# A change to a kernel

A Trainium2 kernel in raw Bass. Each change is traced through the code before it is run; then its result is given, and at the end why.

## The inputs

The reference program's inputs, by name, type and shape:

~~~text
L0_attn_x: float32 [1, 4096, 256]
L0_attn_in_proj_w: float32 [256, 512]
L0_attn_in_proj_b: float32 [512]
L0_attn_conv_w: float32 [256, 1, 3]
L0_attn_conv_b: float32 [256]
L0_attn_logit_a: float32 [256]
L0_attn_ssm_b: float32 [256]
L0_attn_ssm_c: float32 [256]
L0_attn_ssm_d: float32 [256]
L0_attn_out_proj_w: float32 [256, 256]
L0_attn_out_proj_b: float32 [256]
L0_attn_ln_w: float32 [256]
L0_attn_ln_b: float32 [256]
L0_ffn_W1: float32 [256, 1024]
L0_ffn_b1: float32 [1024]
L0_ffn_W2: float32 [1024, 256]
L0_ffn_b2: float32 [256]
L1_attn_w_qkv: float32 [768, 256]
L1_attn_w_out: float32 [256, 256]
L1_attn_b_out: float32 [256]
L1_ffn_slot_query: float32 [1, 16, 256]
L1_ffn_d_Wq: float32 [256, 256]
L1_ffn_d_Wk: float32 [256, 256]
L1_ffn_d_Wv: float32 [256, 256]
L1_ffn_d_Wo: float32 [256, 256]
L1_ffn_d_bq: float32 [256]
L1_ffn_d_bk: float32 [256]
L1_ffn_d_bv: float32 [256]
L1_ffn_d_bo: float32 [256]
L1_ffn_c_Wq: float32 [256, 256]
L1_ffn_c_Wk: float32 [256, 256]
L1_ffn_c_Wv: float32 [256, 256]
L1_ffn_c_Wo: float32 [256, 256]
L1_ffn_c_bq: float32 [256]
L1_ffn_c_bk: float32 [256]
L1_ffn_c_bv: float32 [256]
L1_ffn_c_bo: float32 [256]
L1_ffn_e_ln_g: float32 [16, 256]
L1_ffn_e_ln_b: float32 [16, 256]
L1_ffn_e_W1: float32 [16, 256, 1024]
L1_ffn_e_b1: float32 [16, 1024]
L1_ffn_e_Wg: float32 [16, 256, 1024]
L1_ffn_e_bg: float32 [16, 1024]
L1_ffn_e_W2: float32 [16, 1024, 256]
L1_ffn_e_b2: float32 [16, 256]
~~~

## The kernel

This version passes the check below. Parts that the changes do not touch are left out, as marked.

~~~python
import numpy as np
import concourse.bass as bass
from concourse import mybir
from contextlib import ExitStack
f32 = mybir.dt.float32
bf16 = mybir.dt.bfloat16
ALU = mybir.AluOpType
ACT = mybir.ActivationFunctionType
AX = mybir.AxisListType
ds = bass.ds
P = 128
T = 4096
D = 256
KD = D // P
TILES = T // P
CH = 512
NCH = T // CH
TPC = CH // P
F = 1024
KF = F // P
H = 16
HD = D // H
E = 16
PAIRS = H * E
EPS = 1e-5
SCALE = HD ** -0.5
# ... lines 27 to 45 left out
STATS = 5
class Steps:
    def __init__(self, engine, sem, base=0):
        self.engine, self.sem, self.at = engine, sem, base
    def add(self, instruction):
        instruction.then_inc(self.sem, 1)
        self.at = self.at + 1
    def wait(self):
        self.engine.wait_ge(self.sem, self.at)
# ... lines 55 to 57 left out
        self.at = self.at + 1
# ... lines 59 to 77 left out
def build(nc, A, out, stop=99):
    with ExitStack() as ctx:
        program(nc, A, out, ctx, stop)
def program(nc, A, out, ctx, stop):
    taken = set()
    def sb(name, shape, dt=f32, stack=ctx):
        name += "_again" * (name in taken)
        taken.add(name)
        return stack.enter_context(nc.sbuf_tensor(name, shape, dt))
    sems = {}
    def sem(name):
        if name not in sems:
            sems[name] = ctx.enter_context(nc.semaphore(name))
        return sems[name]
    X = sb("X", [P, TILES, D])
    mv = sb("mv", [P, TILES, 2])
    st6 = sb("st6", [P, TPC, 6])
    mv4 = sb("mv4", [P, TPC, 2])
    sd = sb("sd", [P, TILES])
    rstd = sb("rstd", [P, TILES])
    eps = sb("eps", [P, 1])
    ident = sb("ident", [P, P])
    identb = sb("identb", [P, P], bf16)
# ... lines 101 to 113 left out
    ps = ctx.enter_context(nc.psum_tensor("ps", [P, 8, CH], f32))
    front = [0, 0]
    def norm_tiles(dst, chunk, src=None, m=None, r=None):
        src, m, r = src or X, m or mv, r or rstd
        for t in range(TPC):
            k = chunk * TPC + t
            last = nc.vector.tensor_scalar(dst[:, t:t + 1, :], src[:, ds(k, 1), :], m[:, ds(k, 1), 0:1],
                                           r[:, ds(k, 1)], ALU.subtract, ALU.mult)
        return last
# ... lines 123 to 127 left out
    def stats(dve, steps, chunk, src=None, m=None):
        src, m = src or X, m or mv
        steps.wait_alone()
        for t in range(TPC):
            i = nc.vector.bn_stats(st6[:, t, :], src[:, ds(chunk * TPC + t, 1), :])
        steps.add(i)
        steps.wait_alone()
        for t in range(TPC):
            i = nc.vector.bn_aggr(mv4[:, t, :], st6[:, t, :])
        steps.add(i)
        steps.wait()
        steps.add(nc.vector.tensor_scalar(m[:, ds(chunk * TPC, TPC), :], mv4[:, :, :], 1.0, None, ALU.mult))
    def root(m=None):
        nc.scalar.activation(sd[:, :], (m or mv)[:, :, 1], ACT.Sqrt, bias=eps[:, :]).then_inc(sem("sd_ready"), 1)
    def reciprocal_of_root(dve, nth, dst=None):
# ... lines 143 to 166 stand in the diff
                             (W["lnw"], A["ln_w"].partition_broadcast(P)), (W["lnb"], A["ln_b"].partition_broadcast(P)),
                             (mask, A["c_mask"]), (slotsel, A["c_slot"]), (pick, A["c_pick"]), (cols, A["cols"]),
                             (rows16, A["rows16"]), (eb, A["eb"]), (bo_half, A["c_bo"].partition_broadcast(P)),
                             ]
                    later += [(dW[n], A[n].rearrange("(k p) f -> p k f", p=P)) for n in SLOT_W]
                    for dst, src in later:
                        sp.dma_start(dst[...], src).then_inc(sem("later_loaded"), 16)
                    sp.wait_ge(sem("later_loaded"), 16 * len(later))
# ... lines 175 to 186 stand in the diff
                            act.wait_ge(sem("down_done"), b8 + n + 1)
# ... lines 188 to 200 stand in the diff
                    pe.wait_ge(sem("nT_ready"), base + n)
                    transposes(nbuf[:, par]).then_inc(sem("transposed"), 1)
                def chunk(n, par):
                    pe.wait_ge(sem("nT_ready"), base + n + 1)
                    for f in range(KF):
                        pe.wait_ge(sem("relu_done"), (b8 + n) * KF + f + 1)
                        for k in range(KD):
                            i = nc.tensor.matmul(ps[:, 2 + f % 4, :], w1[:, k, f * P:(f + 1) * P], nT[:, par, k, :],
                                                 start=(k == 0), stop=(k == KD - 1))
                        i.then_inc(sem("up_done"), 1)
                    turn(n + 1, 1 - par)
                    pe.wait_ge(sem("relu_done"), (b8 + n + 1) * KF + 4)
                    pe.wait_ge(sem("x_updated"), b8 + n)
                    for t in range(TPC):
                        for f in range(KF):
                            i = nc.tensor.matmul(ps[:, 6 + t // 2, (t % 2) * D:(t % 2 + 1) * D],
                                                 hT[:, f, t * P:(t + 1) * P], w2[:, f, :],
# ... lines 218 to 255 stand in the diff
                    nc.vector.scalar_tensor_tensor(xc, ps[:, 6:8, :].rearrange("p b (t d) -> p (b t) d", d=D),
                                                   0.5, xc, ALU.mult, ALU.add).then_inc(sem("x_updated"), 1)
# ... lines 258 to 264 stand in the diff
    def scan_layer(W):
# ... lines 266 to 327 stand in the diff
                            for k in range(KD):
                                i = nc.tensor.matmul(ps[:, 2 + c, :], win[:, k, c * P:(c + 1) * P], nT[:, par, k, :],
# ... lines 330 to 446 stand in the diff
        with ExitStack() as s3:
            ring = sb("ring", [P, RING, 4 * F], stack=s3)
            nbuf = sb("s_nbuf", [P, 2, TPC, D], stack=s3)
            nT = sb("s_nT", [P, 2, KD, CH], stack=s3)
            zs = sb("zs", [P, KD, PAIRS], stack=s3)
            rsum = sb("rsum", [P, 2], stack=s3)
            pool_pairs(inst, n8, first, ring, nbuf, nT, zs, rsum)
            xq = sb("xq", [P, KD, PAIRS], stack=s3)
# ... lines 455 to 457 left out
            cross(inst, n8, nbuf, nT, xq, xb, xm)
# ... lines 459 to 472 left out
    def pool_pairs(inst, n8, first, ring, nbuf, nT, zs, rsum):
        ring_of[0] = ring
        base, nbase = front
        front[0] += NCH + 1
        front[1] += 2 * NCH + 3
        with ExitStack() as s4:
# ... lines 479 to 488 left out
            with nc.Block() as block:
                @block.sync
                def _(sp):
                    unit_loads(sp, inst, range(RING))
                @block.scalar
                def _(act):
# ... lines 495 to 499 left out
                    def chunk(n, par):
                        turned(n + 1, 1 - par)
                        act.wait_ge(sem("pool_scored"), n8 + n + 1)
                        nc.scalar.activation(scores[:, :, ds(n * CH, CH)], ps[:, 2 + 2 * par:4 + 2 * par, :],
                                             ACT.Copy).then_inc(sem("scores_saved"), 1)
# ... lines 505 to 508 left out
                    def weigh(n, par):
                        act.wait_ge(sem("prob_turned"), inst * (NCH + 1) + n)
                        for c in range(2):
                            i = nc.scalar.activation(prob[:, par, c, :], scores[:, c, ds((n % NCH) * CH, CH)], ACT.Exp,
                                                     bias=nb[:, c:c + 1], scale=SCALE, accum_out=sums[:, c, ds(n % NCH, 1)])
# ... lines 514 to 520 left out
                def _(pe):
# ... lines 522 to 542 left out
                    def turn(n, par):
                        pe.wait_ge(sem("normed"), nbase + n + 1)
                        pe.wait_ge(sem("nT_ready"), base + n)
                        transposes(nbuf[:, par]).then_inc(sem("transposed"), 1)
# ... lines 547 to 566 left out
                    def pool(n, par):
                        pe.wait_ge(sem("probT_ready"), inst * (NCH + 1) + n + 1)
                        pe.wait_ge(sem("normed"), nbase + NCH + 2 + n + 1)
# ... lines 570 to 586 left out
                def _(dve):
                    s = Steps(dve, sem("pool_start"), inst * 5)
                    if first:
                        f = Steps(dve, sem("fold_step"))
# ... lines 591 to 595 left out
                        f.wait()
                        for k in range(KD):
                            i = nc.vector.tensor_tensor(qb[:, k, :].rearrange("p (h s) -> p h s", h=H),
                                                        sqT[:, k, None, :].to_broadcast([P, H, E]),
                                                        mask[:, k, :, None].to_broadcast([P, H, E]), ALU.mult)
                        i.then_inc(sem("fold_dve"), 1)
                        dve.wait_ge(sem("fold_pe"), 3)
# ... lines 603 to 609 stand in the diff
                        dve.wait_ge(sem("transposed"), base + n + 1)
                        norm_tiles(nbuf[:, par], (n + 2) % NCH).then_inc(sem("normed"), 1)
                        dve.wait_ge(sem("scores_saved"), n8 + n + 1)
                        nc.vector.tensor_reduce(mx8[:, :, ds(n, 1)], scores[:, :, ds(n * CH, CH)], AX.X, ALU.max).then_inc(sem("chunk_max"), 1)
                    with dve.Fori(0, NCH // 2) as i:
                        chunk(2 * i, 0)
                        chunk(2 * i + 1, 1)
                    dve.wait_ge(sem("chunk_max"), n8 + NCH)
                    s.add(nc.vector.tensor_reduce(mx[:, :], mx8[:, :, :], AX.X, ALU.max))
                    s.wait()
                    s.add(nc.vector.tensor_tensor(mx[:, :], mx[:, :], pool_c[:, :], ALU.add))
                    s.wait()
                    s.add(nc.vector.tensor_tensor(nb[:, :], pool_c[:, :], mx[:, :], ALU.subtract))
                    s.wait()
                    nc.vector.tensor_scalar(nb[:, :], nb[:, :], SCALE, None, ALU.mult).then_inc(sem("shift_ready"), 1)
                    dve.wait_ge(sem("transposed"), base + NCH + 1)
                    norm_tiles(nbuf[:, 0], 0).then_inc(sem("normed"), 1)
# ... lines 627 to 629 left out
                    def pool(n, par):
                        dve.wait_ge(sem("pooled"), n8 + n)
                        norm_tiles(nbuf[:, 1 - par], (n + 1) % NCH).then_inc(sem("normed"), 1)
# ... lines 633 to 639 left out
                    s.wait()
# ... lines 641 to 643 left out
    def experts(inst, ring, zs, rsum, xq, xb, xm):
        W = dW
        with ExitStack() as s5:
# ... lines 647 to 653 left out
            hT = sb("e_hT", [P, KD, 32], stack=s5)
# ... lines 655 to 659 left out
            oT = sb("e_oT", [P, KD, E], stack=s5)
# ... lines 661 to 663 left out
            with nc.Block() as block:
                @block.sync
                def _(sp):
                    unit_loads(sp, inst, range(RING, UNITS))
                    sp.wait_ge(sem("y_rows"), inst + 1)
                    sp.dma_start(y16[:, :], ys[0:P:32, :].rearrange("j (g d) -> j g d", g=GROUPS)).then_inc(sem("y_loaded"), 16)
                @block.scalar
                def _(act):
# ... lines 672 to 837 left out
        base, nbase = front
# ... lines 839 to 858 left out
                    def _(sp):
                        ov = out.rearrange("a (n p) d -> (a p) n d", p=P)
                        for n in range(NCH):
                            sp.wait_ge(sem("xx_updated"), n8 + n + 1)
                            sp.dma_start(ov[:, n * TPC:(n + 1) * TPC, :], X[:, n * TPC:(n + 1) * TPC, :]).then_inc(sem("stored"), 16)
                        sp.wait_ge(sem("stored"), 16 * NCH)
                @block.gpsimd
                def _(pool):
                    pool.wait_ge(sem("bo_step"), 1)
                    with pool.Fori(0, NCH) as n:
                        pool.wait_ge(sem("normed"), nbase + n + 1)
                        xc = X[:, ds(n * TPC, TPC), :]
                        nc.gpsimd.tensor_tensor(xc, xc, bo_half[:, None, :].to_broadcast([P, TPC, D]), ALU.add).then_inc(sem("xbias_added"), 1)
# ... lines 872 to 880 left out
                    def step(n, par, tail):
                        if not (tail and n == NCH - 1):
                            weigh(n + 1, 1 - par)
                        act.wait_ge(sem("pr_turned"), n8 + n + 1)
                        act.wait_ge(sem("x_out"), n8 + n)
                        nc.scalar.activation(prT[:, :, :, :], ps[:, 4:6, :], ACT.Copy).then_inc(sem("prT_ready"), 1)
                        if not tail:
                            turned(n + 3, 1 - par)
# ... lines 889 to 895 left out
                    def turn(n, par):
                        pe.wait_ge(sem("normed"), nbase + n + 1)
                        pe.wait_ge(sem("nT_ready"), base + n)
                        transposes(nbuf[:, par]).then_inc(sem("transposed"), 1)
# ... lines 900 to 939 left out
                    def norm(n, par):
                        norm_tiles(nbuf[:, par], n % NCH).then_inc(sem("normed"), 1)
# ... lines 942 to 983 left out
    def attention():
        with ExitStack() as s7:
            wout = sb("wout", [P, KD, D], stack=s7)
            bout = sb("bout", [P, D], stack=s7)
            V = sb("V", [P, KT, D], stack=s7)
            parts = nc.dram_tensor("qk_parts", (2, SPLITS, D, T), bf16, kind="Internal").ap()
# ... lines 990 to 993 left out
    def project(wout, bout, V, parts):
        base, nbase = front
        front[0] += NCH + 1
        front[1] += NCH + 1
        with ExitStack() as s8:
# ... lines 999 to 1006 left out
            with nc.Block() as block:
# ... lines 1008 to 1013 left out
                    def chunk(n, par):
                        sp.wait_ge(sem("rotated"), (n - 1) * ITEMS) if not isinstance(n, int) or n > 1 else None
                        sp.dma_start(rope[:, par, :, :], A["c_rope"][:, :, ds(n * CH, CH)]).then_inc(sem(f"rope_loaded{par}"), 16)
# ... lines 1017 to 1033 left out
                def _(act):
# ... lines 1035 to 1056 left out
                def _(pe):
                    def turn(n, par):
                        pe.wait_ge(sem("normed"), nbase + n + 1)
                        pe.wait_ge(sem("nT_ready"), base + n)
                        transposes(nbuf[:, par]).then_inc(sem("transposed"), 1)
                    def chunk(n, par):
                        turn(n + 1, 1 - par)
                        pe.wait_ge(sem("nT_ready"), base + n + 1)
# ... lines 1065 to 1071 left out
                        for m in range(ITEMS):
                            pe.wait_ge(sem("banks_read"), n * ITEMS + m + 1)
                            for b in range(2):
                                at = 3 * D * b + m * P
# ... lines 1076 to 1085 left out
                def _(pool):
                    pool.sem_inc(sem("split_done"), ITEMS)
                    with pool.Fori(0, NCH) as n:
                        for m in range(ITEMS + 1):
                            if m < ITEMS:
                                pool.wait_ge(sem("first_done"), n * ITEMS + m + 1)
                                nc.gpsimd.tensor_tensor(tb[:, m, :], ta[:, m, :], part[:, m, 0, :], ALU.subtract).then_inc(sem("rest_done"), 1)
                            if m:
                                pool.wait_ge(sem("middle_done"), n * ITEMS + m)
                                nc.gpsimd.tensor_tensor(part[:, m - 1, 2, :], tb[:, m - 1, :], part[:, m - 1, 1, :], ALU.subtract).then_inc(sem("split_done"), 1)
# ... lines 1096 to 1102 stand in the diff
                        steps.at = n * ITEMS
                        dve.wait_ge(sem("transposed"), base + n)
                        norm_tiles(nbuf[:, 1 - par], (n + 1) % NCH).then_inc(sem("normed"), 1)
                        dve.wait_ge(sem(f"rope_loaded{par}"), 16 * (n // 2) + 16)
                        for m in range(ITEMS):
                            b = m % 2
                            scale = SCALE if m < 2 else 1.0
                            dve.wait_ge(sem("qk_done"), n * ITEMS + m + 1)
                            dve.wait_ge(sem("split_done"), n * ITEMS + m + 1)
                            steps.add(nc.vector.scalar_tensor_tensor(ta[:, m, :], ps[:, 2 + 2 * b, :], scale, rope[:, par, 0, :], ALU.mult, ALU.mult))
                            nc.vector.scalar_tensor_tensor(tb[:, m, :], ps[:, 3 + 2 * b, :], scale, rope[:, par, 1, :],
                                                           ALU.mult, ALU.mult).then_inc(sem("banks_read"), 1)
                            steps.wait()
# ... lines 1116 to 1120 left out
    def attend(V, O, parts):
        SC, AV, MB = 0, 4, 5
        SLOT0 = MAXES + 2 + AHEAD
        QL = 2 * TERMS * 16
        with ExitStack() as s9:
# ... lines 1126 to 1141 left out
            with nc.Block() as block:
                @block.sync
                def _(sp):
                    def load(h, b):
                        for r in range(TERMS):
                            at = slice(r * HD, (r + 1) * HD)
# ... lines 1148 to 1173 left out
                def _(act):
# ... lines 1175 to 1339 left out
    def project_out(wout, bout, O):
        base, nbase = front
        front[0] += NCH + 1
        front[1] += NCH + 2
        with ExitStack() as s10:
            nbuf = sb("o_nbuf", [P, 2, TPC, D], stack=s10)
            nT = sb("o_nT", [P, 2, KD, CH], stack=s10)
            Oh = O[:, 1:ROUNDS + 1, :, :, :].rearrange("p (h a) t j d -> p a h t j d", a=2)
            with nc.Block() as block:
                @block.gpsimd
                def _(pool):
                    with pool.Fori(0, NCH) as n:
                        xc = X[:, ds(n * TPC, TPC), :]
                        nc.gpsimd.tensor_tensor(xc, xc, bout[:, None, :].to_broadcast([P, TPC, D]), ALU.add).then_inc(sem("bout_added"), 1)
                @block.scalar
                def _(act):
                    def turned(n, par):
                        act.wait_ge(sem("transposed"), base + n + 1)
                        nc.scalar.activation(nT[:, par, :, :], ps[:, 0:2, :], ACT.Copy).then_inc(sem("nT_ready"), 1)
                    turned(0, 0)
                    with act.Fori(0, NCH // 2) as i:
                        turned(2 * i + 1, 1)
                        turned(2 * i + 2, 0)
                @block.tensor
                def _(pe):
                    def turn(n, par):
                        pe.wait_ge(sem("normed"), nbase + n + 1)
                        pe.wait_ge(sem("nT_ready"), base + n)
                        transposes(nbuf[:, par]).then_inc(sem("transposed"), 1)
# ... lines 1369 to 1382 left out
                def _(dve):
                    steps = Steps(dve, sem("out_step"))
                    PER = STATS
                    def gather(n, par):
# ... lines 1387 to 1389 left out
                        i.then_inc(sem("normed"), 1)
                    def chunk(n, par):
                        steps.at = n * PER
                        dve.wait_ge(sem("transposed"), base + n + 1)
# ... lines 1394 to 1396 left out
                        xc = X[:, ds(n * TPC, TPC), :]
                        nc.vector.tensor_tensor(xc, xc, ps[:, 6:8, :].rearrange("p b (t d) -> p (b t) d", d=D), ALU.add).then_inc(sem("wout_added"), 1)
                        dve.wait_ge(sem("wout_added"), n + 1)
                        stats(dve, steps, n)
                    gather(0, 0)
                    gather(1, 1)
                    with dve.Fori(0, NCH // 2) as i:
                        chunk(2 * i, 0)
                        chunk(2 * i + 1, 1)
    with ExitStack() as s1:
        W = {"w1": sb("w1", [P, KD, F], stack=s1), "w2": sb("w2", [P, KF, D], stack=s1), "b1": sb("b1", [P, KF], stack=s1),
             "b2h": sb("b2h", [P, D], stack=s1), "win": sb("win", [P, KD, 2 * D], stack=s1),
# ... lines 1409 to 1421 stand in the diff
        attention()
    if stop > 5:
        slots(1)
    if stop < 6:
        with nc.Block() as block:
            @block.sync
            def _(sp):
                sp.dma_start(out.rearrange("a (n p) d -> (a p) n d", p=P), X[:, :, :]).then_inc(sem("stored"), 16)
                sp.wait_ge(sem("stored"), 16)
def layout(i):
    g = {k: np.asarray(v) for k, v in i.items()}
    col = lambda v: np.ascontiguousarray(v.reshape(-1, P).T)
# ... lines 1434 to 1459 left out
def kernel(**inputs):
# ... lines 1461 to 1464 left out
    A = {n: nc.dram_tensor("in_" + n, a.shape, mybir.dt.from_np(a.dtype), kind="ExternalInput").ap() for n, a in arrays.items()}
# ... lines 1466 to 1469 left out
~~~

## The check

Each version is built for the chip and then run in the instruction-level simulator with its race detector on. The run must end, and the outputs must be finite and agree with the reference within bounds. A version can fail by a data race, a semaphore race, a deadlock, NaN or inf, wrong values, a read of memory that it has not written, or a refusal by the build. The simulator fills memory that was never written with NaN and refuses most reads of bytes that still belong to an earlier tile.

## Change 1, to the kernel above

~~~diff
--- before.py
+++ after.py
@@ -143,24 +143,28 @@
         dve.wait_ge(sem("sd_ready"), nth)
         nc.vector.reciprocal((dst or rstd)[:, :], sd[:, :]).then_inc(sem("rstd_ready"), 1)
         dve.wait_ge(sem("rstd_ready"), nth)
-    def ffn(inst, W, x_sems):
-        (base, nbase), b8 = front, inst * NCH
+    def ffn(inst, W):
+        (base, nbase), b8, b10 = front, inst * NCH, inst * (NCH + 2)
         front[0] += NCH + 1
         front[1] += NCH + 1
         w1, w2, b1, b2h, nbuf, nT, hT = (W[k] for k in ("w1", "w2", "b1", "b2h", "nbuf", "nT", "hT"))
+        Hb, mvH, rH, lnw, lnb = (W[k] for k in ("Hb", "mvH", "rH", "lnw", "lnb"))
         with nc.Block() as block:
             if inst == 0:
                 @block.sync
                 def _(sp):
                     xv = A["x"].rearrange("a (n p) d -> (a p) n d", p=P)
-                    for n in range(NCH):
-                        sp.dma_start(X[:, n * TPC:(n + 1) * TPC, :], xv[:, n * TPC:(n + 1) * TPC, :]).then_inc(x_sems[n], 16)
-                        if n == 0:
-                            sp.dma_start(w1[:, :, :], A["W1"].rearrange("(k p) f -> p k f", p=P)).then_inc(sem("w_loaded"), 16)
-                            sp.dma_start(w2[:, :, :], A["W2"].rearrange("(k p) f -> p k f", p=P)).then_inc(sem("w_loaded"), 16)
-                            sp.dma_start(ident[:, :], A["c_ident"]).then_inc(sem("w_loaded"), 16)
-                            sp.dma_start(b1[:, :], A["b1"]).then_inc(sem("w_loaded"), 16)
-                            sp.dma_start(b2h[:, :], A["b2"].partition_broadcast(P)).then_inc(sem("w_loaded"), 16)
+                    def load_x(n):
+                        sp.dma_start(X[:, n * TPC:(n + 1) * TPC, :], xv[:, n * TPC:(n + 1) * TPC, :]).then_inc(sem(f"x_loaded{n}"), 16)
+                    load_x(0)
+                    sp.dma_start(ident[:, :], A["c_ident"]).then_inc(sem("ident_loaded"), 16)
+                    sp.dma_start(w1[:, :, :], A["W1"].rearrange("(k p) f -> p k f", p=P)).then_inc(sem("w1_loaded"), 16)
+                    load_x(1)
+                    sp.dma_start(b1[:, :], A["b1"]).then_inc(sem("b_loaded"), 16)
+                    sp.dma_start(b2h[:, :], A["b2"].partition_broadcast(P)).then_inc(sem("b_loaded"), 16)
+                    sp.dma_start(w2[:, :, :], A["W2"].rearrange("(k p) f -> p k f", p=P)).then_inc(sem("w2_loaded"), 16)
+                    for n in range(2, NCH):
+                        load_x(n)
                     later = [(W["win"], A["in_proj_w"].rearrange("(k p) f -> p k f", p=P)),
                              (W["wo"], A["out_proj_w"].rearrange("(k p) f -> p k f", p=P)),
                              (W["c0"], A["ssm_cols"]), (W["ob"], A["out_proj_b"].partition_broadcast(P)),
@@ -175,12 +179,19 @@
             @block.scalar
             def _(act):
                 if inst == 0:
-                    act.wait_ge(sem("stats0"), NCH)
-                root()
-                act.wait_ge(sem("w_loaded"), 80)
-                act.preload_act_table(ACT.Relu)
+                    act.wait_ge(sem("const_ready"), 1)
+                    act.sem_inc(sem("relu_done"), 4)
+                else:
+                    root(mvH)
+                def root_of(n):
+                    act.wait_ge(sem("chunk_stats"), b10 + n + 1)
+                    c = (n % NCH) * TPC
+                    nc.scalar.activation(sd[:, ds(c, TPC)], mv[:, ds(c, TPC), 1], ACT.Sqrt, bias=eps[:, :]).then_inc(sem("root_done"), 1)
+                act.preload_act_table(ACT.Sqrt)
+                root_of(0)
+                root_of(1)
                 if inst == 0:
-                    act.sem_inc(sem("relu_done"), 4)
+                    act.wait_ge(sem("b_loaded"), 32)
                 def chunk(n, par):
                     for f in range(KF):
                         if f == 0:
@@ -188,13 +199,14 @@
                         act.wait_ge(sem("up_done"), (b8 + n) * KF + f + 1)
                         nc.scalar.activation(hT[:, f, :], ps[:, 2 + f % 4, :], ACT.Relu,
                                              bias=b1[:, f:f + 1]).then_inc(sem("relu_done"), 1)
+                    root_of(n + 2)
                 with act.Fori(0, NCH // 2) as i:
                     chunk(2 * i, 0)
                     chunk(2 * i + 1, 1)
             @block.tensor
             def _(pe):
                 if inst == 0:
-                    pe.wait_ge(sem("w_loaded"), 80)
+                    pe.wait_ge(sem("ident_loaded"), 16)
                     pe.sem_inc(sem("down_done"), 1)
                 def turn(n, par):
                     pe.wait_ge(sem("normed"), nbase + n + 1)
@@ -218,38 +230,79 @@
                                                  start=(f == 0), stop=(f == KF - 1))
                     i.then_inc(sem("down_done"), 1)
                 turn(0, 0)
+                if inst == 0:
+                    pe.wait_ge(sem("w1_loaded"), 16)
+                    pe.wait_ge(sem("w2_loaded"), 16)
                 with pe.Fori(0, NCH // 2) as i:
                     chunk(2 * i, 0)
                     chunk(2 * i + 1, 1)
+            if inst == 1:
+                @block.gpsimd
+                def _(pool):
+                    pool.wait_ge(sem("rstd_ready"), 2)
+                    with pool.Fori(0, NCH) as n:
+                        hc = Hb[:, ds(n * TPC, TPC), :]
+                        xc = X[:, ds(n * TPC, TPC), :]
+                        steps = Steps(pool, sem("fin_step"), 3 * n)
+                        for t in range(TPC):
+                            k = n * TPC + t
+                            i = nc.gpsimd.tensor_scalar(Hb[:, ds(k, 1), :], Hb[:, ds(k, 1), :], mvH[:, ds(k, 1), 0:1],
+                                                        rH[:, ds(k, 1)], ALU.subtract, ALU.mult)
+                        steps.add(i)
+                        steps.wait()
+                        steps.add(nc.gpsimd.tensor_tensor(hc, hc, lnw[:, None, :].to_broadcast([P, TPC, D]), ALU.mult))
+                        steps.wait()
+                        steps.add(nc.gpsimd.tensor_tensor(hc, hc, lnb[:, None, :].to_broadcast([P, TPC, D]), ALU.add))
+                        steps.wait()
+                        nc.gpsimd.tensor_tensor(xc, xc, hc, ALU.add).then_inc(sem("fin_done"), 1)
+                    pool.sem_inc(sem("fin_done"), 2)
             @block.vector
             def _(dve):
+                def recip(n):
+                    dve.wait_ge(sem("root_done"), b10 + n + 1)
+                    c = (n % NCH) * TPC
+                    nc.vector.reciprocal(rstd[:, ds(c, TPC)], sd[:, ds(c, TPC)]).then_inc(sem("rstd_chunk"), 1)
                 if inst == 0:
                     s = Steps(dve, sem("dve_start"))
                     s.add(nc.vector.memset(eps[:, :], EPS))
                     s.add(nc.vector.memset(ones[:, :], 1.0))
                     s.add(nc.vector.memset(zeros[:, :], 0.0))
-                    for n in range(NCH):
-                        dve.wait_ge(x_sems[n], 16)
+                    s.wait()
+                    dve.sem_inc(sem("const_ready"), 1)
+                    for n in range(2):
+                        dve.wait_ge(sem(f"x_loaded{n}"), 16)
                         stats(dve, s, n)
                         s.wait()
-                        dve.sem_inc(sem("stats0"), 1)
-                    dve.wait_ge(sem("w_loaded"), 80)
-                    s.add(nc.vector.tensor_scalar(b2h[:, :], b2h[:, :], 0.5, None, ALU.mult))
-                    s.add(nc.vector.tensor_copy(identb[:, :], ident[:, :]))
-                    s.wait()
-                reciprocal_of_root(dve, 1 + 3 * inst)
-                PER = 1 + STATS
-                steps = Steps(dve, sem("ffn_dve"), b8 * PER)
+                        dve.sem_inc(sem("chunk_stats"), 1)
+                else:
+                    s = Steps(dve, sem("fin_start"))
+                    reciprocal_of_root(dve, 2, rH)
+                    for n in range(2):
+                        dve.wait_ge(sem("fin_done"), n + 1)
+                        stats(dve, s, n)
+                        s.wait()
+                        dve.sem_inc(sem("chunk_stats"), 1)
+                recip(0)
+                dve.wait_ge(sem("rstd_chunk"), b10 + 1)
+                PER = 1 + STATS * (1 + inst)
+                steps = Steps(dve, sem(f"ffn_dve{inst}"))
                 norm_tiles(nbuf[:, 0], 0).then_inc(sem("normed"), 1)
+                recip(1)
                 def turned(n, par):
                     dve.wait_ge(sem("transposed"), base + n + 1)
                     nc.vector.tensor_copy(nT[:, par, :, :], ps[:, 0:2, :]).then_inc(sem("nT_ready"), 1)
                 def chunk(n, par):
-                    steps.at = (n + b8) * PER
+                    steps.at = n * PER
+                    dve.wait_ge(sem("rstd_chunk"), b10 + n + 2)
                     dve.wait_ge(sem("transposed"), base + n)
                     norm_tiles(nbuf[:, 1 - par], (n + 1) % NCH).then_inc(sem("normed"), 1)
                     dve.wait_ge(sem("up_done"), (b8 + n) * KF)
                     turned(n + 1, 1 - par)
+                    if inst:
+                        dve.wait_ge(sem("fin_done"), n + 3)
+                        stats(dve, steps, (n + 2) % NCH)
+                    steps.wait()
+                    dve.sem_inc(sem("chunk_stats"), 1)
                     dve.wait_ge(sem("down_done"), b8 + n + 2)
                     xc = X[:, ds(n * TPC, TPC), :]
                     steps.wait()
@@ -258,7 +311,16 @@
                     dve.wait_ge(sem("x_updated"), b8 + n + 1)
                     steps.add(nc.vector.tensor_tensor(xc, xc, b2h[:, None, :].to_broadcast([P, TPC, D]), ALU.add))
                     stats(dve, steps, n)
+                    recip(n + 2)
                 turned(0, 0)
+                if inst == 0:
+                    for n in range(2, NCH):
+                        dve.wait_ge(sem(f"x_loaded{n}"), 16)
+                        stats(dve, s, n)
+                    dve.wait_ge(sem("b_loaded"), 32)
+                    s.add(nc.vector.tensor_scalar(b2h[:, :], b2h[:, :], 0.5, None, ALU.mult))
+                    s.add(nc.vector.tensor_copy(identb[:, :], ident[:, :]))
+                    s.wait()
                 with dve.Fori(0, NCH // 2) as i:
                     chunk(2 * i, 0)
                     chunk(2 * i + 1, 1)
@@ -266,62 +328,63 @@
         base, nbase = front
         front[0] += NCH + 1
         front[1] += NCH + 2
-        nbuf, nT, win, wo, c0, ob, lnw, lnb = (W[k] for k in ("nbuf", "nT", "win", "wo", "c0", "ob", "lnw", "lnb"))
+        nbuf, nT, win, wo, c0, ob = (W[k] for k in ("nbuf", "nT", "win", "wo", "c0", "ob"))
+        uT, Hb, mvH = (W[k] for k in ("uT", "Hb", "mvH"))
         BU, BV, W0, W1, W2, CB, LOGIT, SB, SC, SD = range(10)
         with ExitStack() as s2:
-            uT = sb("uT", [P, NCH + 1, KD, CH], stack=s2)
             vT = sb("vT", [P, KD, T + 2], stack=s2)
-            Hb = uT[:, 0:NCH, :, :].rearrange("p n k c -> p (n k c)").rearrange("p (n d) -> p n d", d=D)
-            mvH = sb("mvH", [P, TILES, 2], stack=s2)
-            rH = sb("rH", [P, TILES], stack=s2)
             decay = sb("decay", [P, KD], stack=s2)
             decays = sb("decays", [P, KD, CH], stack=s2)
-            t1 = sb("t1", [P, CH], stack=s2)
-            vl = W["hT"][:, 0:2, :]
-            bv = W["hT"][:, 2:4, :]
-            dv = W["hT"][:, 4:6, :]
-            hs = W["hT"][:, 6:8, :]
-            hl = sb("hl", [P, KD], stack=s2)
-            y = hs
-            oT = sb("oT", [P, 2, KD, CH], stack=s2)
-            rn = sb("rn", [P, TPC, D], stack=s2)
+            t1 = sb("t1", [P, 2, KD, CH], stack=s2)
+            hs = sb("hs", [P, 2, KD, CH], stack=s2)
+            bv, dv = ([W["hT"][:, 4 * par + 2 * m:4 * par + 2 * m + 2, :] for par in range(2)] for m in range(2))
+            oT = t1
+            rn = nbuf
             col = lambda j, k: c0[:, j, k:k + 1]
+            cols_of = lambda n: vT[:, :, ds(n * CH, CH)]
             with nc.Block() as block:
                 @block.scalar
                 def _(act):
                     root()
                     nc.scalar.activation(decay[:, :], c0[:, LOGIT, :], ACT.Sigmoid).then_inc(sem("decay_ready"), 1)
                     act.preload_act_table(ACT.Silu)
-                    def project(n):
-                        for k in range(KD):
-                            act.wait_ge(sem("uv_done"), 2 * n + 1)
-                            nc.scalar.activation(uT[:, ds(n, 1), k, :], ps[:, 2 + k:3 + k, :], ACT.Identity, bias=col(BU, k))
-                        for k in range(KD):
-                            act.wait_ge(sem("uv_done"), 2 * n + 2)
-                            i = nc.scalar.activation(vT[:, k, ds((n % NCH) * CH + 1, CH)], ps[:, 4 + k, :], ACT.Silu, bias=col(BV, k))
-                        i.then_inc(sem("uv_saved"), 1)
                     def turned(n, par):
                         act.wait_ge(sem("transposed"), base + n + 1)
                         nc.scalar.activation(nT[:, par, :, :], ps[:, 0:2, :], ACT.Copy).then_inc(sem("nT_ready"), 1)
                     def chunk(n, par):
                         turned(n + 1, 1 - par)
-                        project(n + 1)
-                        act.wait_ge(sem("y_ready"), n + 1)
-                        nc.scalar.activation(y[:, :, :], y[:, :, :], ACT.Silu).then_inc(sem("gate_ready"), 1)
+                        for k in range(KD):
+                            act.wait_ge(sem("uv_done"), 2 * n + 1)
+                            nc.scalar.activation(uT[:, ds(n, 1), k, :], ps[:, 2 + k:3 + k, :], ACT.Identity, bias=col(BU, k))
+                        for k in range(KD):
+                            act.wait_ge(sem("uv_done"), 2 * n + 2)
+                            i = nc.scalar.activation(vT[:, k, ds(n * CH + 1, CH)], ps[:, 4 + k, :], ACT.Silu, bias=col(BV, k))
+                        i.then_inc(sem("uv_saved"), 1)
+                        act.wait_ge(sem("uv_saved"), n + 1)
+                        act.wait_ge(sem("conv_done"), n)
+                        for k in range(KD):
+                            i = nc.scalar.activation(t1[:, par, k, :], vT[:, k, ds(n * CH, CH)], ACT.Identity,
+                                                     bias=col(CB, k), scale=col(W0, k))
+                        i.then_inc(sem("t1_ready"), 1)
                     turned(0, 0)
-                    project(0)
                     with act.Fori(0, NCH // 2) as i:
                         chunk(2 * i, 0)
                         chunk(2 * i + 1, 1)
-                    act.wait_ge(sem("h_saved"), NCH)
-                    root(mvH)
+                    act.sem_inc(sem("uv_saved"), 1)
+                    with act.Fori(0, NCH) as n:
+                        act.wait_ge(sem("y_done"), n + 2)
+                        nc.scalar.activation(cols_of(n), cols_of(n), ACT.Silu).then_inc(sem("gate_ready"), 1)
+                    act.wait_ge(sem("gated"), NCH)
+                    act.sem_inc(sem("gate_ready"), 1)
                 @block.tensor
                 def _(pe):
+                    pe.wait_ge(sem("later_loaded"), 32)
                     def turn(n, par):
                         pe.wait_ge(sem("normed"), nbase + n + 1)
                         pe.wait_ge(sem("nT_ready"), base + n)
                         transposes(nbuf[:, par]).then_inc(sem("transposed"), 1)
                     def project(n, par):
+                        turn(n + 1, 1 - par)
                         pe.wait_ge(sem("nT_ready"), base + n + 1)
                         pe.wait_ge(sem("uv_saved"), n)
                         for c in range(2 * KD):
@@ -330,117 +393,132 @@
                                                      start=(k == 0), stop=(k == KD - 1))
                             if c % KD == KD - 1:
                                 i.then_inc(sem("uv_done"), 1)
-                    def chunk(n, par):
-                        turn(n + 1, 1 - par)
-                        project(n + 1, 1 - par)
+                    def output(n, par):
                         pe.wait_ge(sem("gated"), n + 1)
                         pe.wait_ge(sem("h_saved"), n)
                         for t in range(TPC):
                             for k in range(KD):
-                                i = nc.tensor.matmul(ps[:, 6 + t // 2, (t % 2) * D:(t % 2 + 1) * D],
+                                i = nc.tensor.matmul(ps[:, 6 - 2 * par + t // 2, (t % 2) * D:(t % 2 + 1) * D],
                                                      oT[:, par, k, t * P:(t + 1) * P], wo[:, k, :],
                                                      start=(k == 0), stop=(k == KD - 1))
                         i.then_inc(sem("wo_done"), 1)
                     turn(0, 0)
-                    project(0, 0)
                     with pe.Fori(0, NCH // 2) as i:
-                        chunk(2 * i, 0)
-                        chunk(2 * i + 1, 1)
+                        project(2 * i, 0)
+                        project(2 * i + 1, 1)
+                    with pe.Fori(0, NCH // 2) as i:
+                        output(2 * i, 0)
+                        output(2 * i + 1, 1)
                 @block.gpsimd
                 def _(pool):
-                    def chunk(n, par):
-                        for k in range(KD):
-                            pool.wait_ge(sem("conv_done"), 2 * n + k + 1)
-                            pool.sem_inc(sem("conv_seen"), 1)
-                            nc.gpsimd.tensor_scalar(bv[:, k, :], vl[:, k, :], col(SB, k), None, ALU.mult)
-                            nc.gpsimd.tensor_scalar(dv[:, k, :], vl[:, k, :], col(SD, k), None, ALU.mult).then_inc(sem("bd_ready"), 1)
+                    def terms(n, par):
+                        pool.wait_ge(sem("y_done"), n)
+                        pool.wait_ge(sem("conv_done"), n + 2)
+                        pool.sem_inc(sem("conv_seen"), 1)
+                        for k in range(KD):
+                            v = vT[:, k, ds(n * CH, CH)]
+                            nc.gpsimd.tensor_scalar(bv[par][:, k, :], v, col(SB, k), None, ALU.mult)
+                            i = nc.gpsimd.tensor_scalar(dv[par][:, k, :], v, col(SD, k), None, ALU.mult)
+                        i.then_inc(sem("bd_ready"), 1)
+                    def residual(n, par):
+                        pool.wait_ge(sem("h_saved"), n)
+                        pool.sem_inc(sem("rn_seen"), 1)
+                        for t in range(TPC):
+                            k = n * TPC + t
+                            i = nc.gpsimd.tensor_scalar(rn[:, par, t:t + 1, :], X[:, ds(k, 1), :], mv[:, ds(k, 1), 0:1],
+                                                        rstd[:, ds(k, 1)], ALU.subtract, ALU.mult)
+                        i.then_inc(sem("rn_ready"), 1)
                         pool.wait_ge(sem("rn_ready"), n + 1)
-                        nc.gpsimd.tensor_tensor(rn[:, :, :], rn[:, :, :], ob[:, None, :].to_broadcast([P, TPC, D]),
+                        nc.gpsimd.tensor_tensor(rn[:, par, :, :], rn[:, par, :, :], ob[:, None, :].to_broadcast([P, TPC, D]),
                                                 ALU.add).then_inc(sem("rnb_ready"), 1)
                     with pool.Fori(0, NCH // 2) as i:
-                        chunk(2 * i, 0)
-                        chunk(2 * i + 1, 1)
-                    pool.wait_ge(sem("h_saved"), NCH)
-                    with pool.Fori(0, NCH) as n:
-                        xc = X[:, ds(n * TPC, TPC), :]
-                        nc.gpsimd.tensor_tensor(xc, xc, lnb[:, None, :].to_broadcast([P, TPC, D]), ALU.add).then_inc(sem("xb_ready"), 1)
+                        terms(2 * i, 0)
+                        terms(2 * i + 1, 1)
+                    pool.wait_ge(sem("transposed"), base + NCH + 1)
+                    with pool.Fori(0, NCH // 2) as i:
+                        residual(2 * i, 0)
+                        residual(2 * i + 1, 1)
                 @block.vector
                 def _(dve):
                     s = Steps(dve, sem("scan_start"))
-                    s.add(nc.vector.memset(hl[:, :], 0.0))
+                    s.add(nc.vector.memset(hs[:, 1, :, CH - 1:CH], 0.0))
                     s.add(nc.vector.memset(vT[:, :, 0:1], 0.0))
                     s.add(nc.vector.memset(vT[:, :, T + 1:T + 2], 0.0))
                     s.add(nc.vector.memset(decays[:, :, :], 1.0))
                     s.wait()
+                    dve.sem_inc(sem("conv_done"), 1)
+                    dve.sem_inc(sem("y_done"), 1)
+                    dve.sem_inc(sem("h_saved"), 1)
                     dve.wait_ge(sem("decay_ready"), 1)
                     for k in range(KD):
                         s.add(nc.vector.tensor_scalar(decays[:, k, :], decays[:, k, :], decay[:, k:k + 1], None, ALU.mult))
                     s.wait()
-                    reciprocal_of_root(dve, 2)
-                    norm_tiles(nbuf[:, 0], 0).then_inc(sem("normed"), 1)
-                    norm_tiles(nbuf[:, 1], 1).then_inc(sem("normed"), 1)
-                    PER = 8 + STATS
+                    reciprocal_of_root(dve, 1)
+                    def norm(n, par):
+                        norm_tiles(nbuf[:, par], n % NCH).then_inc(sem("normed"), 1)
+                    PER = 2 * KD
                     steps = Steps(dve, sem("scan_dve"))
-                    def chunk(n, par):
-                        steps.at = n * PER
+                    def convolve(n, par):
                         dve.wait_ge(sem("uv_saved"), n + 2)
-                        for k in range(KD):
-                            v = lambda o: vT[:, k, ds(n * CH + o, CH)]
-                            steps.wait()
-                            steps.add(nc.vector.tensor_scalar(t1[:, :], v(0), col(W0, k), col(CB, k), ALU.mult, ALU.add))
-                            steps.wait()
-                            steps.add(nc.vector.scalar_tensor_tensor(t1[:, :], v(1), col(W1, k), t1[:, :], ALU.mult, ALU.add))
-                            steps.wait()
-                            dve.wait_ge(sem("bd_ready"), 2 * n)
-                            nc.vector.scalar_tensor_tensor(vl[:, k, :], v(2), col(W2, k), t1[:, :], ALU.mult,
-                                                           ALU.add).then_inc(sem("conv_done"), 1)
-                            dve.wait_ge(sem("conv_done"), 2 * n + k + 1)
-                        dve.wait_ge(sem("h_saved"), n)
-                        norm_tiles(rn, n).then_inc(sem("rn_ready"), 1)
-                        dve.wait_ge(sem("gated"), n)
-                        for k in range(KD):
-                            dve.wait_ge(sem("bd_ready"), 2 * n + k + 1)
-                            steps.add(nc.vector.tensor_tensor_scan(hs[:, k, :], decays[:, k, :], bv[:, k, :], hl[:, k:k + 1],
-                                                                   ALU.mult, ALU.add))
+                        dve.wait_ge(sem("t1_ready"), n + 1)
+                        v = lambda o, k: vT[:, k, ds(n * CH + o, CH)]
+                        for k in range(KD):
+                            steps.add(nc.vector.scalar_tensor_tensor(t1[:, par, k, :], v(1, k), col(W1, k), t1[:, par, k, :], ALU.mult, ALU.add))
                         steps.wait()
-                        steps.add(nc.vector.tensor_copy(hl[:, :], hs[:, :, CH - 1]))
+                        for k in range(KD):
+                            i = nc.vector.scalar_tensor_tensor(v(0, k), v(2, k), col(W2, k), t1[:, par, k, :], ALU.mult, ALU.add)
+                        i.then_inc(sem("conv_done"), 1)
+                    def scan(n, par):
+                        dve.wait_ge(sem("bd_ready"), n + 1)
+                        dve.wait_ge(sem("y_done"), n + 1)
+                        for k in range(KD):
+                            steps.add(nc.vector.tensor_tensor_scan(hs[:, par, k, :], decays[:, k, :], bv[par][:, k, :],
+                                                                   hs[:, 1 - par, k, CH - 1:CH], ALU.mult, ALU.add))
                         steps.wait()
                         for k in range(KD):
-                            i = nc.vector.scalar_tensor_tensor(y[:, k, :], hs[:, k, :], col(SC, k), dv[:, k, :], ALU.mult, ALU.add)
-                        i.then_inc(sem("y_ready"), 1)
+                            i = nc.vector.scalar_tensor_tensor(vT[:, k, ds(n * CH, CH)], hs[:, par, k, :], col(SC, k), dv[par][:, k, :],
+                                                               ALU.mult, ALU.add)
+                        i.then_inc(sem("y_done"), 1)
+                    def step(n, par, tail=False):
+                        steps.at = KD + n * PER
+                        if not tail:
+                            dve.wait_ge(sem("transposed"), base + n + 3)
+                            norm(n + 4, par)
+                        if not (tail and n == NCH - 1):
+                            convolve(n + 1, 1 - par)
+                        scan(n, par)
+                    norm(0, 0)
+                    norm(1, 1)
+                    for n in range(2):
                         dve.wait_ge(sem("transposed"), base + n + 1)
-                        norm_tiles(nbuf[:, par], (n + 2) % NCH).then_inc(sem("normed"), 1)
+                        norm(2 + n, n)
+                    convolve(0, 0)
+                    with dve.Fori(0, NCH // 2 - 1) as i:
+                        step(2 * i, 0)
+                        step(2 * i + 1, 1)
+                    step(NCH - 2, 0, True)
+                    step(NCH - 1, 1, True)
+                    gsteps = Steps(dve, sem("h_step"))
+                    def gate(n, par):
                         dve.wait_ge(sem("gate_ready"), n + 1)
+                        chunk = n % NCH
+                        nc.vector.tensor_tensor(oT[:, par, :, :], cols_of(chunk), uT[:, ds(chunk, 1), :, :].rearrange("p a k c -> p (a k) c"),
+                                                ALU.mult).then_inc(sem("gated"), 1)
+                    def output(n, par):
+                        gsteps.at = n * (1 + STATS)
                         dve.wait_ge(sem("wo_done"), n)
-                        nc.vector.tensor_tensor(oT[:, par, :, :], y[:, :, :], uT[:, ds(n, 1), :, :].rearrange("p a k c -> p (a k) c"), ALU.mult).then_inc(sem("gated"), 1)
+                        gate(n + 1, 1 - par)
                         dve.wait_ge(sem("rnb_ready"), n + 1)
                         dve.wait_ge(sem("wo_done"), n + 1)
-                        steps.add(nc.vector.tensor_tensor(Hb[:, ds(n * TPC, TPC), :], rn[:, :, :],
-                                                          ps[:, 6:8, :].rearrange("p b (t d) -> p (b t) d", d=D), ALU.add))
-                        stats(dve, steps, n, Hb, mvH)
-                        steps.wait()
+                        gsteps.add(nc.vector.tensor_tensor(Hb[:, ds(n * TPC, TPC), :], rn[:, par, :, :],
+                                                           ps[:, 6 - 2 * par:8 - 2 * par, :].rearrange("p b (t d) -> p (b t) d", d=D), ALU.add))
+                        gsteps.wait()
                         dve.sem_inc(sem("h_saved"), 1)
+                        stats(dve, gsteps, n, Hb, mvH)
+                    gate(0, 0)
                     with dve.Fori(0, NCH // 2) as i:
-                        chunk(2 * i, 0)
-                        chunk(2 * i + 1, 1)
-                    reciprocal_of_root(dve, 3, rH)
-                    FPER = 3 + STATS
-                    fin = Steps(dve, sem("scan_fin"))
-                    with dve.Fori(0, NCH) as n:
-                        fin.at = n * FPER
-                        hc = Hb[:, ds(n * TPC, TPC), :]
-                        xc = X[:, ds(n * TPC, TPC), :]
-                        for t in range(TPC):
-                            k = n * TPC + t
-                            i = nc.vector.tensor_scalar(Hb[:, ds(k, 1), :], Hb[:, ds(k, 1), :], mvH[:, ds(k, 1), 0:1],
-                                                        rH[:, ds(k, 1)], ALU.subtract, ALU.mult)
-                        fin.add(i)
-                        fin.wait()
-                        fin.add(nc.vector.tensor_tensor(hc, hc, lnw[:, None, :].to_broadcast([P, TPC, D]), ALU.mult))
-                        fin.wait()
-                        dve.wait_ge(sem("xb_ready"), n + 1)
-                        fin.add(nc.vector.tensor_tensor(xc, xc, hc, ALU.add))
-                        stats(dve, fin, n)
+                        output(2 * i, 0)
+                        output(2 * i + 1, 1)
     def slots(inst):
         n8 = inst * NCH
         first = inst == 0
@@ -603,7 +681,7 @@
                         nc.vector.tensor_copy(pool_q[:, :, :], ps[:, 7, :].rearrange("p (k e) -> p k e", k=KD))
                         nc.vector.tensor_copy(pool_c[:, :], ps[:, 6, 0:2]).then_inc(sem("fold_dve"), 1)
                         dve.wait_ge(sem("fold_dve"), 3)
-                    reciprocal_of_root(dve, 5 + inst * 2)
+                    reciprocal_of_root(dve, 3 + inst * 2)
                     norm_tiles(nbuf[:, 0], 0).then_inc(sem("normed"), 1)
                     norm_tiles(nbuf[:, 1], 1).then_inc(sem("normed"), 1)
                     def chunk(n, par):
@@ -1096,7 +1174,7 @@
                 @block.vector
                 def _(dve):
                     dve.sem_inc(sem("banks_read"), 2)
-                    reciprocal_of_root(dve, 6)
+                    reciprocal_of_root(dve, 4)
                     steps = Steps(dve, sem("rot_step"))
                     norm_tiles(nbuf[:, 0], 0).then_inc(sem("normed"), 1)
                     def chunk(n, par):
@@ -1409,13 +1487,14 @@
              "wo": sb("wo", [P, KD, D], stack=s1), "c0": sb("c0", [P, 12, KD], stack=s1),
              "ob": sb("ob", [P, D], stack=s1), "lnw": sb("lnw", [P, D], stack=s1), "lnb": sb("lnb", [P, D], stack=s1),
              "nbuf": sb("nbuf", [P, 2, TPC, D], stack=s1), "nT": sb("nT", [P, 2, KD, CH], stack=s1),
-             "hT": sb("hT", [P, KF, CH], stack=s1)}
-        x_sems = [sem(f"x_loaded{n}") for n in range(NCH)]
-        ffn(0, W, x_sems)
+             "hT": sb("hT", [P, KF, CH], stack=s1),
+             "uT": sb("uT", [P, NCH, KD, CH], stack=s1), "mvH": sb("mvH", [P, TILES, 2], stack=s1), "rH": sb("rH", [P, TILES], stack=s1)}
+        W["Hb"] = W["uT"][:, :, :, :].rearrange("p n k c -> p (n k c)").rearrange("p (n d) -> p n d", d=D)
+        ffn(0, W)
         if stop > 1:
             scan_layer(W)
         if stop > 2:
-            ffn(1, W, x_sems)
+            ffn(1, W)
     if stop > 3:
         slots(0)
     if stop > 4:
~~~

### Trace

1. The hunks in order.
   - `ffn` setup: `x_sems` is dropped, `b10` is added, loads are split over `ident_loaded`, `w1_loaded`, `b_loaded`, `w2_loaded`.
   - `ffn` scalar: `root_of` per chunk, with `chunk_stats` and `root_done`, on `sd` slices.
   - `ffn` tensor: split load waits. `ffn` gpsimd, inst 1: finishes `Hb` and adds it to X, with `fin_step` and `fin_done`.
   - `ffn` vector: `recip`, `rstd_chunk`, lookahead stats, new PER.
   - scan: `uT` is shared, `vT` is convolved in place, `t1`/`oT` and `hs` are doubled, `rn = nbuf`, output banks alternate 6,7 and 4,5.
   - root numbers become 3/5 and 4; `uT`, `mvH`, `rH`, `Hb` move to s1.

2. Space. The old scan held uT 36 KiB, vT 32, decays 4, t1 2, oT 8, rn 4. The new one holds uT 32, vT 32, decays 4, t1 8, hs 8. That is 84 KiB against 86, so the peak does not grow.

3. Root numbering. ffn(0) no longer issues a whole-tile root. Scan gives `sd_ready` 1, ffn(1) gives 2, then slots(0) 3, project 4, slots(1) 5. These match `reciprocal_of_root` arguments 1, 2, 3, 4, 5, and `pool.wait_ge(sem("rstd_ready"), 2)`.

4. ffn(0) loads. Who orders `b1` before Relu? `act.wait_ge(sem("b_loaded"), 32)` covers both DMAs on it. Vector scales `b2h` after the same 32. PE waits for ident before transposing, then for w1 and w2 before its loop. `eps` is covered by `const_ready`.

5. ffn chunk pipeline. `chunk_stats` gets 2 up front and 8 in the loop, 10 in all, equal to `b10` per instance. `root_of(n + 2)` waits b10+n+3, given by vector trip n before `down_done`. At n=0 vector needs transposed base+2, which PE issues after the up matmuls, whose Relus precede `root_of(2)` on scalar. No cycle. `recip(n + 2)` then gives `rstd_chunk` n+3, and trip n+1 asks for exactly that. At n=7 the norm wants 9, supplied by recip(8) at n=6. PER is 6 or 11: stats is five adds if `wait_alone` adds one, as the fragment and STATS=5 agree.

6. Does `sd` collide in ffn(1)? `root(mvH)` writes all of it; `root_of(0)` waits for the first `chunk_stats`, which vector gives after `rstd_ready` 2, hence after the read. Ordered.

7. Scan, convolution. Scalar trip n reads column n*CH of vT into t1[par] before `t1_ready`; `convolve(n)` then writes n*CH to n*CH+511. Convolve(n+1) begins reading at (n+1)*CH, so the in-place result is never reread as input. `v(2)` of chunk n reaches into chunk n+1, covered by `uv_saved` n+2. For n=7 that is 9: eight saves plus `act.sem_inc`. Scalar has already waited `uv_saved` for 8 in its last trip, so that extra increment cannot stand in for a save. The t1 reuse wait `conv_done` n means convolution n-2, given the initial 1.

8. Scan, recurrence. `terms(n)` waits `conv_done` n+2 (convolution n) and `y_done` n (scan n-2, freeing bv[par]). `scan(n)` waits `y_done` n+1, so hs[1-par] is stable. Step counts: convolve(0) leaves 2, each step starts at 2+4n and adds 4, the last one, without a convolve, 2. The memset of hs[:,1,:,511] feeds scan 0.

9. `rn = nbuf`. Norms 0 to 9 are 10, matching `front[1] += NCH + 2`. Could norm(9), into nbuf[1], meet residual(1)? Pool first passes terms(7), which needs `conv_done` 9 from convolve(7) in step 6. Norm(9) sits in step 5 on the same vector queue, which the Trainium skill's PSUM page calls strict FIFO, and step 5's later waits stand between. The transpose of nbuf[0] is covered by transposed base+9.

10. Output banks. Output(1) uses 4,5, last read by scalar's Silu of projection 7. `gated` 2 needs `gate_ready` 2, which scalar gives after all those reads. `h_saved` n, with its initial 1, frees the bank pair of n-2. `gate(8)` reads chunk 0 of uT, now Hb, but its output is unused, and `gate_ready` 9 follows `gated` 8.

11. ffn(1) gpsimd. The increments of `fin_done` are `nc.gpsimd.tensor_tensor(xc, xc, hc, ALU.add).then_inc(sem("fin_done"), 1)` eight times, then `pool.sem_inc(sem("fin_done"), 2)`. The extra 2 serve trips n=6 and n=7, whose waits are 9 and 10. By trip: n=0 waits 3, n=3 waits 6, n=5 waits 8 and then runs `stats(dve, steps, 7)`, which reads X chunk 7. Is the wait for 8 met only by the eighth add?

12. Before the trailing `sem_inc` no wait is placed after the last add: `steps.wait()` precedes that add, and the loop ends there. The Trainium skill's PSUM page states that a sequencer-only semaphore op waits only until earlier instructions are dispatched, not until they complete. With the seventh add complete and the eighth in flight, the semaphore can go 7 → 9. The wait for 8 then passes while gpsimd is still writing X chunk 7.

13. Does anything else hold vector back? Up to the n=5 wait, `root_done`, `rstd_chunk`, `transposed` and `down_done` do not depend on the eighth gpsimd add. Vector at n=5 has no other wait on it. With the seventh add also in flight, 6+2 = 8 would be possible too, but the eighth group's `fin_step` waits make that unlikely. The suspicion stays open: different increments can meet the waits for 8 and 9, and the increment of 2 is unordered with the add's own increment.

14. Contrast within the change: the `uv_saved` extra comes after a wait for the true total, the `gate_ready` extra comes after a wait for `gated` 8, and `chunk_stats` increments come after `steps.wait()`. Only `fin_done` lacks this.

15. Weighing. Counts, banks, buffer reuse and space close. The one open fault is `fin_done` in ffn(1), present in the semaphore structure whatever the timing; the stale read of X chunk 7 follows only on some schedules. A race detector should name the semaphore first. The forecast is a semaphore race.

Verdict before the run: it fails with a semaphore race (chance of passing: 14 in 100).

### Result

The version failed with a semaphore race.

~~~text
SemaphoreRace: DVE (I-2737) waits for semaphore $147 fin_done >= 8, which can be met by Pool (I-2386) (incremented it to 8) and also by Pool (I-2391) (incremented it to 10): on hardware the wait may pass after either.
~~~

## Trying a fix

Steps 11 to 13 found this fault. In the message, Pool (I-2386), to 8, is the eighth add; Pool (I-2391), to 10, is `pool.sem_inc(sem("fin_done"), 2)`. DVE (I-2737) is the n=5 wait. The repair must order that increment after the adds it follows.

~~~diff
--- before.py
+++ after.py
@@ -256,4 +256,5 @@
                         steps.wait()
                         nc.gpsimd.tensor_tensor(xc, xc, hc, ALU.add).then_inc(sem("fin_done"), 1)
+                    pool.wait_ge(sem("fin_done"), NCH)
                     pool.sem_inc(sem("fin_done"), 2)
             @block.vector
~~~

The new wait needs all eight adds, so the increment of 2 follows every increment that the wait for 8 counts. Only Pool's own adds feed it, and they do not depend on the later increment, so no cycle arises. The total stays 10, which serves the waits for 9 and 10, and no space changes. The remaining risk is a second fault hidden behind this one, in the scan or in left-out code; the traced counts make a pass likely. Chance of passing: 83 in 100.

The patched version passed the check.

The pass confirms the missing wait as the fault and shows that no second fault in this check lay behind it; the patched version was not run on a chip. The patch cures the fault: the total stays 10, and vector's trip at n=5 waits for real adds alone. The other hunks were tested only together.

## Why change 1 failed

A top-up of a semaphore has to come after the wait it must not feed, or after the increments that this wait counts; here it came after neither. That the count can jump early rests on the Trainium skill's PSUM page: a sequencer-only semaphore op follows the dispatch of earlier engine work, not its completion. Before the change, vector itself made this add into X, through `fin.add(...)`, and took the statistics on its own queue, with no `fin_done` and no top-up.

A chip would be harmed on such a schedule: `stats(dve, steps, (n + 2) % NCH)` would read X chunk 7 while gpsimd still writes it (not run).

The trace in hindsight. Steps 11 and 12 decided it, and they hold. Step 13 is false where it says "different increments can meet the waits for 8 and 9". With one add in flight the wait for 9 is met by the extra in either order (8 to 10, or 7 to 9). The wait that either of the two increments alone can then meet is the one for 8; the wait for 10 needs both, whichever lands last. The message names only 8. Step 13 also calls the jump from 6 to 8 possible but unlikely, and it is ruled out: the last `steps.wait()` before the eighth add waits for a gpsimd instruction that each core reaches only after its share of the seventh add, so the seventh add is complete by then. For the wait for 8, the result settles the suspicion that step 13 left open. Step 5 rested partly on the left-out `wait_alone`, inferred from a fragment and STATS=5.

To carry over. When a `sem_inc` tops up a semaphore that engine instructions also raise, take each wait that must not count the top-up, and check that the top-up is ordered after that wait or after the increments that the wait counts, directly or through another semaphore. A `steps.wait()` placed before the last of those increments does not give the second order.
